# A change to a kernel

A Trainium2 kernel in raw Bass. Each change is traced through the code before it is run; then its result is given, and at the end why.

## The inputs

From the reference program:

~~~python
kernel_name = 'mk_adj_ffn_d1_adj_256_29fe9d'
_drawn_inputs = setup_inputs
def setup_inputs(seed: int = 0):
    np.random.seed(seed)
    _w = jnp.asarray
    def _rec_inputs():
        import jax
        import jax.numpy as jnp
        _gk = jax.random.key(seed)
        x = -0.0005207 + 1.001 * jax.random.normal(jax.random.fold_in(_gk, 1), (8192, 256), jnp.float32)
        _a = jax.random.bernoulli(jax.random.fold_in(_gk, 2), 0.000488281, (8192, 8192))
        adj = _a.astype(jnp.int32)
        return x, adj
    x, adj = _rec_inputs()
    def _L0_gnn_setup():
        import jax, jax.numpy as jnp
        import numpy as np
        ALPHA = 0.2
        MASK_VAL = -9000000000000000.0
        key = jax.random.key(seed)
        k1, k2, k3, k4 = jax.random.split(key, 4)
        N, Fin, Fout = (8192, 256, 256)
        h = jax.random.normal(k1, (N, Fin), dtype=jnp.float32)
        adj = jax.random.randint(k2, (N, N), 0, 2, dtype=jnp.int32)
        W = jax.random.normal(k3, (Fin, Fout), dtype=jnp.float32) * 0.06
        a = jax.random.normal(k4, (2 * Fout, 1), dtype=jnp.float32) * 0.06
        return {'h': h, 'adj': adj, 'W': W, 'a': a}
    _L0_gnn_all = _L0_gnn_setup()
    _L0_gnn_in = {k: v for k, v in _L0_gnn_all.items() if k in ('W', 'a', )}
    del _L0_gnn_all
    def _L0_ffn_setup():
        import jax, jax.numpy as jnp
        import numpy as np
        B, K, D = (512, 16, 256)
        E = 32
        H = int(D * 0.25)
        key = jax.random.key(seed)
        ks = jax.random.split(key, 7)
        d_rs = D ** (-0.5)
        h_rs = H ** (-0.5)
        x = jax.random.normal(ks[0], (B, K, D), dtype=jnp.float32)
        router_w = jax.random.uniform(ks[1], (E, D), jnp.float32, -d_rs, d_rs)
        router_b = jax.random.uniform(ks[2], (E,), jnp.float32, -d_rs, d_rs)
        W1 = jax.random.uniform(ks[3], (E, D, H), jnp.float32, -h_rs, h_rs)
        b1 = jax.random.uniform(ks[4], (E, H), jnp.float32, -h_rs, h_rs)
        W2 = jax.random.uniform(ks[5], (E, H, D), jnp.float32, -d_rs, d_rs)
        b2 = jax.random.uniform(ks[6], (E, D), jnp.float32, -d_rs, d_rs)
        return {'x': x, 'router_w': router_w, 'router_b': router_b, 'W1': W1, 'b1': b1, 'W2': W2, 'b2': b2}
    _L0_ffn_all = _L0_ffn_setup()
    _L0_ffn_in = {k: v for k, v in _L0_ffn_all.items() if k in ('router_w', 'router_b', 'W1', 'b1', 'W2', 'b2', )}
    del _L0_ffn_all
    return {
        "x": x,
        "adj": adj,
        "L0_gnn_W": _L0_gnn_in["W"],
        "L0_gnn_a": _L0_gnn_in["a"],
        "L0_ffn_router_w": _L0_ffn_in["router_w"],
        "L0_ffn_router_b": _L0_ffn_in["router_b"],
        "L0_ffn_W1": _L0_ffn_in["W1"],
        "L0_ffn_b1": _L0_ffn_in["b1"],
        "L0_ffn_W2": _L0_ffn_in["W2"],
        "L0_ffn_b2": _L0_ffn_in["b2"],
    }
def setup_inputs(seed=0):
    import zlib
    import numpy as np
    out = dict(_drawn_inputs(seed))
    spreads = {}
    factors = {'L0_ffn_b1': 6.415}
    for name, (base, spread) in spreads.items():
        noise = np.random.default_rng([zlib.crc32(name.encode()), seed]).standard_normal(out[name].shape)
        drawn = base * np.exp(spread * noise) if base else spread * noise
        out[name] = jnp.asarray(drawn.astype(out[name].dtype))
    for name, factor in factors.items():
        out[name] = (out[name] * factor).astype(out[name].dtype)
    return out
~~~

## The kernel

This version passes the check below. Parts that the changes do not touch are left out, as marked.

~~~python
import concourse.bass as bass
from concourse import mybir
from collections import namedtuple
from contextlib import ExitStack
P = 128
D = 256
DH = D // P
E = 32
H = 64
ROW = 260
Q = 4
TOP = 8
K = 16
KD = 5
KT = K - KD
GATHERS = KD + 1
RING = 12
STORES = 3
TAIL = 3
THIRDS = 3
# ... lines 21 to 23 left out
GROUP = 8
EPS = 1e-5
ALPHA = 0.2
# ... lines 27 to 32 stand in the diff
    bf16, f8 = mybir.dt.bfloat16, mybir.dt.float8e4
    ALU, ACT, AX = mybir.AluOpType, mybir.ActivationFunctionType, mybir.AxisListType
    N = x.shape[0]
    NS = N // P
    NG = NS // GROUP
    LAG = NG // 2
# ... lines 39 to 44 left out
    NONE_WORD = 0.9375 - 2 * DIGITS
# ... lines 46 to 51 stand in the diff
        def sb(name, shape, dt=f32):
            return ctx.enter_context(nc.sbuf_tensor(name, shape, dt))
        def ps(name, shape, dt=f32):
            return ctx.enter_context(nc.psum_tensor(name, shape, dt))
        def sem(name):
            return ctx.enter_context(nc.semaphore(name))
        ident = sb("ident", [P, P])
        ones_f = sb("ones_f", [P, P])
        ones_b = sb("ones_b", [P, P], bf16)
        before = sb("before", [P, P], bf16)
# ... lines 62 to 66 left out
        expert_no = sb("expert_no", [P, E])
        region_base = sb("region_base", [P, E])
        direction = sb("direction", [P, E])
        first_block = sb("first_block", [P, E])
        tokens = sb("tokens", [P, E])
# ... lines 72 to 79 left out
        part_no = sb("part_no", [P, 1])
        pad_row = sb("pad_row", [P, ROW])
# ... lines 82 to 90 left out
        w2_sb = x_flat[:, 0:E * D].rearrange("p (e n) -> p e n", e=E)
        w1_sb = x_flat[:, E * D:E * D + E * (DH * H + 1)].rearrange("p (e n) -> p e n", e=E)
# ... lines 93 to 97 left out
        diag = sb("diag", [P, 8, P])
# ... lines 99 to 136 left out
        G = [G_all[:, i * GROUP:i * GROUP + GATHERS, :] for i in range(2)]
# ... lines 138 to 144 left out
        rden = [sb(f"rden{i}", [P, 1]) for i in range(2)]
        table_rows_sb = [G_all[:, i * GROUP:(i + 1) * GROUP, :] for i in range(2)]
        hh = sb("hh", [P, D])
# ... lines 148 to 160 left out
        count = sb("count", [P, E])
# ... lines 162 to 165 left out
        nbi = sb("nbi", [P, E], i32)
        nbj = sb("nbj", [P, E], i32)
        cum = [sb(f"cum{i}", [P, E // 2 + E]) for i in range(3)]
        le = sb("le", [P, E])
# ... lines 170 to 175 stand in the diff
        scores = raw_all[:, 0:N].bitcast(f32)
        adj_block = sb("adj_block", [P, P], i32)
# ... lines 178 to 183 left out
        xb = [free[:, i * ROW:(i + 1) * ROW] for i in range(RING)]
        xr = [xb[i][:, 0:D] for i in range(2)]
        xnb = [sb(f"xnb{i}", [P, D]) for i in range(2)]
        xTb = [sb(f"xTb{i}", [P, DH, P]) for i in range(2)]
        w1_b = [sb(f"w1_b{i}", [P, H + P]) for i in range(2)]
        hT = [sb(f"hT{i}", [P, P]) for i in range(2)]
        yb = [free[:, RING * ROW + i * D:RING * ROW + (i + 1) * D] for i in range(STORES)]
        tok = [sb(f"tok{i}", [P, 1], u32) for i in range(STORES)]
        psF = [ps(f"psF{i}", [P, 512]) for i in range(2)]
        psW = [ps(f"psW{i}", [P, 512]) for i in range(2)]
        psO = [ps(f"psO{i}", [P, 512]) for i in range(2)]
        psT = ps("psT", [P, 512])
# ... lines 196 to 203 stand in the diff
        v_const = sem("v_const")
# ... lines 205 to 221 left out
        a_sg = sem("a_sg")
        v_top = sem("v_top")
# ... lines 224 to 238 left out
        null_out = sem("null_out")
# ... lines 240 to 242 left out
        pe_o = sem("pe_o")
        a_h = sem("a_h")
        v_post = sem("v_post")
        v_place = sem("v_place")
# ... lines 247 to 249 left out
        a_x2 = sem("a_x2")
        pe_lg = sem("pe_lg")
        pe_cum = sem("pe_cum")
        xr_in = [sem(f"xr_in{i}") for i in range(2)]
        sc_out = [sem(f"sc_out{i}") for i in range(2)]
# ... lines 255 to 257 left out
        d_wh = sem("d_wh")
# ... lines 259 to 264 stand in the diff
        xb_in = [sem(f"xb_in{i}") for i in range(RING)]
        v_xb = sem("v_xb")
        pe_xb = sem("pe_xb")
        a_xb = sem("a_xb")
        a_w1 = sem("a_w1")
        pe_h = sem("pe_h")
        a_hT = sem("a_hT")
        pe_y = sem("pe_y")
        v_y = sem("v_y")
        y_out = [sem(f"y_out{i}") for i in range(STORES)]
        VP = 8
        VE = 9
        VD = 12
        VS = 5
        VT = 4
# ... lines 280 to 297 left out
        def rounds_of_six(eng, step):
# ... lines 299 to 302 left out
            def loop(u0, u1):
                assert u0 % 2 == 0 and (u1 - u0) % 6 == 0
                with eng.Fori(0, (u1 - u0) // 6) as i:
                    for c in range(6):
                        turn, rest = divmod(u0 + first + c, THIRDS)
                        step(i * 6 + (u0 + c), c % 2, does(u0), (i * 2 + turn, rest))
            peeled(0, 4)
            loop(4, NS - LAG - 2)
            peeled(NS - LAG - 2, NS + 2)
        def half_place(strip, h):
            turn, rest = strip
            n = 2 * rest + h
            return n % THIRDS, turn * 2 + n // THIRDS
        def dense_strips(eng, step):
            with eng.Fori(0, NS // 2) as i:
                for par in range(2):
# ... lines 319 to 344 stand in the diff
        def _(sp):
# ... lines 346 to 366 left out
            def load_weights(part):
                if part == 0:
                    sp.wait_ge(v_post, W_STRIP * VP + 2 * VP + 3)
                    sp.nop(nofuse=True)
                    sp.dma_start(w2_sb[H:H + 1, :, :], b2.rearrange("(o e) n -> o e n", o=1)).then_inc(ffn_in, 16)
                    with nc.allow_non_contiguous_dma(reason="a small matrix, transposed"):
                        sp.dma_start(w1_sb[0:H, :, DH * H], b1.rearrange("e n -> n e")).then_inc(ffn_in, 16)
                quarter = E // LAG
                e = part * quarter
                sp.dma_start(w2_sb[0:H, e:e + quarter, :], W2[e:e + quarter].rearrange("e k n -> k e n")).then_inc(ffn_in, 16)
# ... lines 377 to 392 stand in the diff
            flag = sp.value_load(flag_i[0:1, 0:1], min_val=0, max_val=4 * P)
# ... lines 394 to 420 left out
            sp.wait_ge(null_out, 16)
            sp.nop(nofuse=True)
            sp.wait_ge(sc_out[0], 8 * NS)
# ... lines 424 to 434 stand in the diff
            pool.memset(ones_f[:, :], 1.0).then_inc(consts, 1)
            pool.memset(ones_b[:, :], 1.0).then_inc(consts, 1)
            pool.memset(ident[:, :], 0.0).then_inc(consts, 1)
# ... lines 438 to 528 left out
            def scatter(w, par):
                pool.wait_ge(v_place, w * VE + VE + VE)
                pool.nop(nofuse=True)
                pool.indirect_dma_start(
                    out=region[:, :], out_offset=bass.IndirectOffsetOnAxis(ap=posu[par][:, 0:1], axis=0),
                    in_=x1[par][:, :], in_offset=None, bounds_check=last_region_row, oob_is_err=False
                ).then_inc(sc_out[par], 16)
            def gather_tail(u, par):
# ... lines 537 to 542 stand in the diff
            def step(u, par, do):
                if do.fetch:
# ... lines 545 to 552 stand in the diff
            pool.wait_ge(v_flag, 6)
# ... lines 554 to 578 stand in the diff
        @block.scalar
        def _(act):
# ... lines 581 to 612 left out
            groups(act, group)
            def attention_sum(w, par):
                act.wait_ge(pe_o, w + 3)
                act.wait_ge(v_post, w * VP + VP + 2)
                act.activation(hh[:, :], psO[par][:, 0:D], ACT.Copy, scale=rden[par][:, 0:1]).then_inc(a_h, 1)
            def elu_exp(w):
                act.wait_ge(v_post, w * VP + 2 * VP + 1)
                act.activation(ex[:, :], um[:, :], ACT.Exp).then_inc(a_ex, 1)
            def transposes2(w):
# ... lines 622 to 627 left out
            def count_tail(u, par):
                act.wait_ge(pe_slot, u + 1)
                act.wait_ge(v_dec, u * VD + VD)
                with nc.allow_low_precision(reason="counts of at most 11 are exact"):
                    act.activation(tail_sign[par][:, :], keys[:, bass.ds(u, 1), KD:K].rearrange("p o k -> p (o k)"), ACT.Sign,
# ... lines 633 to 638 stand in the diff
                signs(LAG, 0, q, divmod(LAG, THIRDS))
            def step(u, par, do, strip):
                if do.post:
                    attention_sum(u - 1, 1 - par)
                if do.prepare:
# ... lines 644 to 649 stand in the diff
                    signs(u + LAG + 1, 1 - par, 1, strip)
                if do.attend:
# ... lines 652 to 657 stand in the diff
            rounds_of_six(act, step)
            act.wait_ge(v_flag, 6)
            flag = act.value_load(flag_i[0:1, 0:1], min_val=0, max_val=4 * P)
            with act.If(flag > 0):
                def dense(t, par):
                    with act.Fori(0, NS) as b:
                        act.wait_ge(d_v, t * DV_STRIP + NS * DV_A + 2 + b * 2 + 1)
                        act.activation(diag[:, 1, :], scores[:, bass.ds(b * P, P)], ACT.Exp, bias=nmx[:, 0:1],
                                       accum_out=dsum[:, bass.ds(b, 1)]).then_inc(d_a, 1)
                    act.wait_ge(d_v, (t + 1) * DV_STRIP + 1)
                    act.wait_ge(v_post, (t + NS) * VP + 2 * VP)
                    act.activation(hh[:, :], dacc[:, :], ACT.Copy, scale=rden[0][:, 0:1]).then_inc(a_h, 1)
                    elu_exp(t + NS)
# ... lines 671 to 694 stand in the diff
            v.sem_inc(v_xn, 2 * GROUP)
            v.sem_inc(v_top, Q)
# ... lines 697 to 1023 left out
            def flag_sum():
                v.wait_ge(pe_flag, 1)
                v.tensor_reduce(most_tail[:, :], psW[0][0:1, P:P + NS], AX.X, ALU.max).then_inc(v_flag, 1)
# ... lines 1027 to 1032 stand in the diff
                return (w - par) * 8
            def step(u, par, do):
                t, w, y = u + LAG, u - 1, u - 2
# ... lines 1036 to 1041 stand in the diff
                if do.decode:
# ... lines 1043 to 1081 left out
                if do.decode:
# ... lines 1083 to 1088 stand in the diff
                    place_argmax(y)
# ... lines 1090 to 1093 left out
                if do.place:
# ... lines 1095 to 1100 stand in the diff
                    flag_sum()
            rounds(v, step)
            n = 0
            def planned(ins):
                nonlocal n
# ... lines 1106 to 1116 stand in the diff
                v.wait_ge(v_plan, planned(v.tensor_copy(nbf[:, :], nbj[:, :])))
                src = 0
                for shift in (1, 2, 4, 8, 16):
                    dst = 2 if src == 1 else 1
                    v.wait_ge(v_plan, planned(v.tensor_tensor(sums[dst][:, :], sums[src][:, :], cum[src][:, margin - shift:margin - shift + E],
                                            ALU.add)))
                    src = dst
                v.wait_ge(v_plan, planned(v.tensor_scalar(le[:, :], sums[src][:, :], part_no[:, 0:1], None, ALU.is_le)))
                v.wait_ge(v_plan, planned(v.tensor_reduce(plan[:, 0:1], le[:, :], AX.X, ALU.add)))
                def pick(col, row, of):
                    v.wait_ge(v_plan, planned(v.tensor_tensor_reduce(out=le2[:, :], in0=row[:, :], in1=of[:, :], scale=1.0, scalar=0.0,
                                                   op0=ALU.mult, op1=ALU.add, accum_out=plan[:, col:col + 1])))
                pick(1, le, nbf)
# ... lines 1130 to 1136 stand in the diff
                v.wait_ge(v_plan, planned(v.tensor_tensor(plan[:, 2:3], plan[:, 2:3], plan[:, 7:8], ALU.subtract)))
                v.wait_ge(v_plan, planned(v.tensor_scalar(plan[:, 5:6], plan[:, 0:1], float(E), float(NULL_ROW), ALU.is_ge, ALU.mult)))
                v.wait_ge(v_plan, planned(v.tensor_tensor(plan[:, 2:3], plan[:, 2:3], plan[:, 3:4], ALU.mult)))
                v.wait_ge(v_plan, planned(v.tensor_tensor(plan[:, 4:5], plan[:, 4:5], plan[:, 5:6], ALU.add)))
                v.wait_ge(v_plan, planned(v.tensor_tensor(plan[:, 6:7], plan[:, 2:3], plan[:, 4:5], ALU.add)))
                assert n == done * PLAN_STEPS + PLAN_ROWS
                v.wait_ge(v_plan, planned(v.tensor_scalar(steps_f[:, 0:1], sums[src][0:1, E - 1:E], float(TAIL), None, ALU.add)))
                v.wait_ge(v_plan, planned(v.tensor_scalar(turn_of[:, :], expert_no[0:1, :], float(RING), steps_f[:, 0:1],
                                                          ALU.mult, ALU.is_lt)))
# ... lines 1146 to 1157 stand in the diff
                v.wait_ge(v_place, NS * VE + VE)
                v.tensor_copy(count[:, :], region_base[:, :])
                v.engine_nop().then_inc(d_v, 1)
                def dense(t, par):
                    A = t * DV_STRIP + 1
# ... lines 1163 to 1189 left out
                    v.wait_ge(d_v, at + 2 + 2 * NS)
                    v.tensor_reduce(den[:, :], dsum[:, :], AX.X, ALU.add)
                    v.drain()
# ... lines 1193 to 1213 stand in the diff
            pe.sem_inc(pe_wh, 2)
            pe.sem_inc(pe_o, 2)
# ... lines 1216 to 1305 left out
            def tail_scores(u, par):
# ... lines 1307 to 1310 left out
                pe.matmul(psW[1][:, 0:KT], to_row[par][:, :], slot_s[:, :], start=True, stop=True).then_inc(pe_row_s, 1)
            def tail_weights(u, par):
                pe.wait_ge(a_p, u + 1)
                pe.nop(nofuse=True)
                pe.matmul(psW[1][:, 0:KT], to_slot[par][:, :], pr[:, KD:K], start=True, stop=True).then_inc(pe_slot_p, 1)
            def weighted_sum(u, par):
                pe.wait_ge(v_diag, 3 * u + 1)
                pe.wait_ge(a_h, u + 1)
                pe.nop(nofuse=True)
                for k in range(KD):
                    pe.matmul(psO[par][:, 0:D], diag[:, k, :], G[par][:, k, 0:D], start=(k == 0), stop=False)
                pe.wait_ge(v_diag, 3 * u + 3)
                pe.matmul(psO[par][:, 0:D], diag[:, KD, :], G[par][:, KD, 0:D], start=False, stop=True).then_inc(pe_o, 1)
            def post_transposes(w):
                pe.wait_ge(v_post, w * VP + 2 * VP + 8)
                pe.wait_ge(a_x2, w + 1)
                pe.nop(nofuse=True)
                for h in range(DH):
                    mm = pe.transpose(psT[:, h * P:(h + 1) * P], xn2[:, h * P:(h + 1) * P], ident[:, :])
                mm.then_inc(pe_t2, 1)
            def logits(w):
                pe.wait_ge(v_place, w * VE + 7)
                pe.wait_ge(a_x2, w + 2)
                pe.nop(nofuse=True)
                for h in range(DH):
                    mm = pe.matmul(psL[:, 0:E], xT2[:, h, :], rw_t[:, h, :], start=(h == 0), stop=(h == DH - 1))
                mm.then_inc(pe_lg, 1)
            def ranks(w):
                pe.wait_ge(v_place, w * VE + VE + 5)
                pe.matmul(psC[:, 2 * E:3 * E], before[:, :], oh[:, :], start=True, stop=True)
                pe.matmul(psC[:, 3 * E:4 * E], ones_b[:, :], oh[:, :], start=True, stop=True).then_inc(pe_cum, 1)
            def flag_counts():
# ... lines 1343 to 1348 left out
                pe.matmul(psW[0][0:1, P:P + NS], ones_b[:, 0:1], tails[:, :], start=True, stop=True).then_inc(pe_flag, 1)
            pe.wait_ge(v_w, 3 * DH + 1)
# ... lines 1351 to 1357 stand in the diff
                    tail_ends(u + 2)
                if do.search:
                    fold(u + LAG, par, 0)
                if do.ahead:
                    keep_busy(u, par, 2)
                if do.attend:
                    tail_weights(u, par)
                if do.ahead:
                    keep_busy(u, par, 4)
                if do.attend:
                    weighted_sum(u, par)
                if do.place:
                    logits(u - 2)
                if do.search:
# ... lines 1372 to 1381 stand in the diff
                    flag_counts()
            rounds(pe, step)
# ... lines 1384 to 1392 left out
            with pe.If(flag > 0):
# ... lines 1394 to 1406 left out
# ... lines 1407 to 1432 stand in the diff
    import numpy as np
# ... lines 1434 to 1441 left out
    N = arrays["in_x"].shape[0]
# ... lines 1443 to 1447 left out
~~~

## The check

Each version is built for the chip and then run in the instruction-level simulator with its race detector on. The run must end, and the outputs must be finite and agree with the reference within bounds. A version can fail by a data race, a semaphore race, a deadlock, NaN or inf, wrong values, a read of memory that it has not written, or a refusal by the build. The simulator fills memory that was never written with NaN and refuses most reads of bytes that still belong to an earlier tile.

## Change 1, to the kernel above

~~~diff
--- before.py
+++ after.py
@@ -27,6 +27,8 @@
 MASK_VAL = -9000000000000000.0
 TINY = 1.0e-20
 NO_TOKEN = 1.0e6
+EARLY = 36
+Blocks = namedtuple("Blocks", "first plan psX psH psY")
 Does = namedtuple("Does", "ahead search decode attend fetch prepare post place")
 def gat_moe(nc, x, adj, gW, ga, rw, rb, W1, b1, W2, b2, out, table, region):
     f32, i32, u32 = mybir.dt.float32, mybir.dt.int32, mybir.dt.uint32
@@ -46,6 +48,10 @@
     SPAN = N + 2 * P
     BLOCKS = NS + E - 1
     NULL_ROW = E // 2 * SPAN
+    SNAP = NS - LAG - 1
+    CHUNKS = {(NS - LAG, 1): 5, (NS - LAG + 1, 0): 4, (NS - LAG + 1, 1): 4, (NS - LAG + 2, 0): 4, (NS - LAG + 2, 1): 4,
+              (NS - LAG + 3, 0): 4, (NS - LAG + 3, 1): 4, (NS, 0): 3, (NS, 1): 3, (NS + 1, 0): 2, (NS + 1, 1): 2}
+    assert EARLY % RING == 0 and EARLY % STORES == 0 and EARLY <= P and sum(CHUNKS.values()) == EARLY + TAIL
     assert RING % STORES == 0 and RING % 2 == 0 and TAIL % STORES == 0 and 2 * GROUP >= GROUP + GATHERS and BLOCKS // RING <= E and LAG % 2 == 0 and NS % (2 * GROUP) == 0 and NS >= LAG + 4 and 3 * RING <= BLOCKS <= P
     ctx = ExitStack()
     with ctx:
@@ -170,6 +176,10 @@
         le2 = sb("le2", [P, E])
         plan = sb("plan", [P, 8])
         plan_i = sb("plan_i", [1, 2 * P], i32)
+        early_i = sb("early_i", [1, 2 * P], i32)
+        base_rest = sb("base_rest", [P, E])
+        first_rest = sb("first_rest", [P, E])
+        done_e = sb("done_e", [P, E])
         steps_f = sb("steps_f", [1, 2])
         turn_of = sb("turn_of", [1, E])
         steps_i = sb("steps_i", [1, 2], i32)
@@ -196,8 +206,10 @@
         psL = ps("psL", [P, 512])
         psC = psL
         psXn = [psT, psO[0], psO[1]]
-        psX = [psF[0], psW[0]]
-        psH = [psL, psW[1]]
+        early = Blocks(first=0, plan=early_i, psX=[psF[0][:, 0:D], psF[0][:, D:2 * D]], psH=[psF[1][:, 0:P], psF[1][:, P:2 * P]],
+                       psY=[psF[1][:, D:2 * D], psW[1][:, D:2 * D]])
+        rest = Blocks(first=EARLY, plan=plan_i, psX=[psF[0][:, 0:D], psW[0][:, 0:D]], psH=[psL[:, 0:P], psW[1][:, 0:P]],
+                      psY=[psO[0][:, 0:D], psO[1][:, 0:D]])
         const_in = sem("const_in")
         ffn_in = sem("ffn_in")
         consts = sem("consts")
@@ -259,6 +271,8 @@
         d_v = sem("d_v")
         d_pe = sem("d_pe")
         d_a = sem("d_a")
+        v_early = sem("v_early")
+        pe_early = sem("pe_early")
         v_plan = sem("v_plan")
         pe_plan = sem("pe_plan")
         pad_out = sem("pad_out")
@@ -319,26 +333,33 @@
                     step(i * 2 + par, par)
         DV_A = 7
         DV_STRIP = NS * DV_A + 2 + NS * 2 + 1
+        EARLY_ROWS = 21
+        EARLY_STEPS = EARLY_ROWS + 8
         PLAN_ROWS = 24
         PLAN_STEPS = PLAN_ROWS + 7
         TURNS = BLOCKS // RING
+        def run_blocks(i, r, turn, of, stages):
+            for stage, lag in stages:
+                if not isinstance(i, int) or 0 <= i - lag < (EARLY if of is early else BLOCKS):
+                    stage(i - lag, (r - lag) % RING, of.first // RING + (turn if lag <= r else turn - 1), of)
+        def early_blocks(u, part, stages):
+            if isinstance(u, int) and (u, part) in CHUNKS:
+                i0 = sum(n for at, n in CHUNKS.items() if at < (u, part))
+                for i in range(i0, i0 + CHUNKS[u, part]):
+                    run_blocks(i, i % RING, i // RING, early, stages)
         def blocks_loop(eng, stages):
-            def step(i, r, turn):
-                for stage, lag in stages:
-                    if not isinstance(i, int) or 0 <= i - lag < BLOCKS:
-                        stage(i - lag, (r - lag) % RING, turn if lag <= r else turn - 1)
             eng.wait_ge(v_plan, PLAN_STEPS)
             eng.nop(nofuse=True)
             steps = eng.value_load(steps_i[0:1, 0:1], min_val=1, max_val=BLOCKS + TAIL)
             for r in range(RING):
-                step(r, r, 0)
+                run_blocks(r, r, 0, rest, stages)
             with eng.Fori(1, TURNS) as turn:
                 with eng.If(steps > turn * RING):
                     for r in range(RING):
-                        step(turn * RING + r, r, turn)
+                        run_blocks(turn * RING + r, r, turn, rest, stages)
             with eng.If(steps > TURNS * RING):
                 for i in range(TURNS * RING, BLOCKS + TAIL):
-                    step(i, i % RING, i // RING)
+                    run_blocks(i, i % RING, i // RING, rest, stages)
             return steps
         block = ctx.enter_context(nc.Block())
         @block.sync
@@ -377,16 +398,35 @@
                 for h in range(DH):
                     sp.dma_start(w1_sb[:, e:e + quarter, h * H:(h + 1) * H],
                                  W1[e:e + quarter, h * P:(h + 1) * P, :].rearrange("e p n -> p e n")).then_inc(ffn_in, 16)
-            def load_pads(part):
-                for e in range(part * E // LAG, (part + 1) * E // LAG):
-                    at = e // 2 * SPAN + e % 2 * (SPAN - P)
-                    sp.dma_start(region[at:at + P, :], pad_row[:, :]).then_inc(pad_out, 16)
+            def load_pad(e):
+                at = e // 2 * SPAN + e % 2 * (SPAN - P)
+                sp.dma_start(region[at:at + P, :], pad_row[:, :]).then_inc(pad_out, 16)
+            def load_block(n, r, turn, of):
+                row = sp.value_load(of.plan[0:1, bass.ds(n, 1)], min_val=0, max_val=NULL_ROW)
+                sp.wait_ge(v_y, n + (of.first + 1))
+                sp.nop(nofuse=True)
+                sp.dma_start(xb[r][:, :], region[bass.ds(row, P), :]).then_inc(xb_in[r], 16)
+            def load_early():
+                sp.wait_ge(v_early, EARLY_STEPS)
+                sp.nop(nofuse=True)
+                sp.wait_ge(a_sg, NS * Q)
+                sp.nop(nofuse=True)
+                sp.wait_ge(null_out, 16)
+                sp.nop(nofuse=True)
+                for par in range(2):
+                    sp.wait_ge(sc_out[par], 16 * ((SNAP - par) // 2))
+                    sp.nop(nofuse=True)
+                for i in range(EARLY):
+                    run_blocks(i, i % RING, i // RING, early, [(load_block, 0)])
+                    if i < E:
+                        load_pad(i)
             def step(u, par, do, strip):
                 if do.ahead:
                     load_strip(u + LAG + 1, strip)
-                if isinstance(u, int) and NS - LAG <= u < NS:
-                    load_weights(u - NS + LAG)
-                    load_pads(u - NS + LAG)
+                if isinstance(u, int) and u == SNAP:
+                    for part in range(LAG):
+                        load_weights(part)
+                    load_early()
             rounds_of_six(sp, step)
             sp.wait_ge(v_flag, 6)
             sp.nop(nofuse=True)
@@ -424,11 +464,6 @@
             sp.nop(nofuse=True)
             sp.wait_ge(sc_out[1], 8 * NS)
             sp.nop(nofuse=True)
-            def load_block(b, r, turn):
-                row = sp.value_load(plan_i[0:1, bass.ds(b, 1)], min_val=0, max_val=NULL_ROW)
-                sp.wait_ge(v_y, b + 1)
-                sp.nop(nofuse=True)
-                sp.dma_start(xb[r][:, :], region[bass.ds(row, P), :]).then_inc(xb_in[r], 16)
             blocks_loop(sp, [(load_block, 0)])
         @block.gpsimd
         def _(pool):
@@ -537,6 +572,13 @@
                 pool.wait_ge(v_tail_idx, u + 1)
                 pool.nop(nofuse=True)
                 gather(par, KD, GATHERS, gat)
+            def store_block(n, r, turn, of):
+                pool.wait_ge(v_y, n + (of.first + 1 + RING))
+                pool.nop(nofuse=True)
+                pool.indirect_dma_start(
+                    out=out[:, :], out_offset=bass.IndirectOffsetOnAxis(ap=tok[r % STORES][:, 0:1], axis=0),
+                    in_=yb[r % STORES][:, :], in_offset=None, bounds_check=last_row, oob_is_err=False
+                ).then_inc(y_out[r % STORES], 16)
             gather_waits(0, 0)
             gather(0, 0, KD, gat)
             gather_tail(0, 0)
@@ -545,8 +587,10 @@
                     gather_waits(u + 1, 1 - par)
                     gather(1 - par, 0, KD, gat)
                     gather_tail(u + 1, 1 - par)
+                early_blocks(u, 0, [(store_block, TAIL)])
                 if do.post:
                     inverse_std(u - 1, 1 - par)
+                early_blocks(u, 1, [(store_block, TAIL)])
                 if do.place:
                     scatter(u - 2, par)
             rounds(pool, step)
@@ -554,25 +598,21 @@
             pool.nop(nofuse=True)
             flag = pool.value_load(flag_i[0:1, 0:1], min_val=0, max_val=4 * P)
             with pool.If(flag > 0):
+                for k in range(STORES):
+                    pool.wait_ge(y_out[k], 16 * (EARLY // STORES))
+                    pool.nop(nofuse=True)
                 def dense(t, par):
                     inverse_std(t + NS, par)
                     scatter(t + NS, par)
                 dense_strips(pool, dense)
                 pool.wait_ge(v_plan, 2 * PLAN_STEPS)
-            def store_block(b, r, turn):
-                pool.wait_ge(v_y, b + 1 + RING)
-                pool.nop(nofuse=True)
-                pool.indirect_dma_start(
-                    out=out[:, :], out_offset=bass.IndirectOffsetOnAxis(ap=tok[r % STORES][:, 0:1], axis=0),
-                    in_=yb[r % STORES][:, :], in_offset=None, bounds_check=last_row, oob_is_err=False
-                ).then_inc(y_out[r % STORES], 16)
             steps = blocks_loop(pool, [(store_block, TAIL)])
             with pool.If(steps > TURNS * RING):
                 for k in range(STORES):
-                    pool.wait_ge(y_out[k], 16 * ((BLOCKS + STORES - 1 - k) // STORES))
+                    pool.wait_ge(y_out[k], 16 * ((EARLY + BLOCKS + STORES - 1 - k) // STORES))
                     pool.nop(nofuse=True)
             with pool.If(steps < TURNS * RING + 1):
-                rows_out = pool.value_load(steps_i[0:1, 1:2], min_val=16, max_val=16 * BLOCKS)
+                rows_out = pool.value_load(steps_i[0:1, 1:2], min_val=16, max_val=16 * (EARLY + BLOCKS))
                 for k in range(STORES):
                     pool.wait_ge(y_out[k], rows_out)
                     pool.nop(nofuse=True)
@@ -633,6 +673,21 @@
                                    accum_out=tails[:, bass.ds(u, 1)]).then_inc(a_tail, 1)
                 act.activation(tail_row[par][:, 0:KT], keys[:, bass.ds(u, 1), KD:K].rearrange("p o k -> p (o k)"),
                                ACT.Copy).then_inc(a_tail, 1)
+            def copy_xT(n, r, turn, of):
+                act.wait_ge(pe_xb, n + (of.first + 1))
+                act.activation(xTb[r % 2][:, :, :].rearrange("p h n -> p (h n)"), of.psX[r % 2], ACT.Copy).then_inc(a_xb, 1)
+            def copy_w1(n, r, turn, of):
+                e = act.value_load(of.plan[0:1, bass.ds(n + P, 1)], min_val=0, max_val=E - 1)
+                if not isinstance(n, int) or n + of.first >= 2:
+                    act.wait_ge(a_hT, n + (of.first - 1))
+                act.activation(w1_b[r % 2][:, 0:DH * H + 1], w1_sb[:, bass.ds(e, 1), :].rearrange("p o n -> p (o n)"),
+                               ACT.Copy).then_inc(a_w1, 1)
+            def hidden(n, r, turn, of):
+                act.wait_ge(pe_h, n + (of.first + 1))
+                act.wait_ge(a_w1, n + (of.first + 1))
+                act.activation(hT[r % 2][0:H, :], of.psH[r % 2][0:H, :], ACT.Relu,
+                               bias=w1_b[r % 2][0:H, DH * H:DH * H + 1]).then_inc(a_hT, 1)
+            stages = [(copy_xT, 1), (hidden, 2), (copy_w1, 0)]
             for u in range(2):
                 count_tail(u, u)
             for q in range(Q):
@@ -644,6 +699,7 @@
                     count_tail(u + 2, par)
                 if do.ahead:
                     signs(u + LAG + 1, 1 - par, 0, strip)
+                early_blocks(u, 0, stages)
                 if do.place:
                     transposes2(u - 2)
                 if do.ahead:
@@ -652,6 +708,11 @@
                     softmax_exp(u)
                 if do.post:
                     elu_exp(u - 1)
+                if isinstance(u, int) and u == SNAP + 1:
+                    act.wait_ge(ffn_in, 16 * (2 + 3 * LAG))
+                    act.wait_ge(v_early, EARLY_STEPS)
+                    act.nop(nofuse=True)
+                early_blocks(u, 1, stages)
                 if do.ahead:
                     signs(u + LAG + 1, 1 - par, 2, strip)
                     signs(u + LAG + 1, 1 - par, 3, strip)
@@ -671,24 +732,7 @@
                     transposes2(t + NS)
                 dense_strips(act, dense)
                 act.wait_ge(v_plan, 2 * PLAN_STEPS)
-            def copy_xT(b, r, turn):
-                act.wait_ge(pe_xb, b + 1)
-                act.activation(xTb[r % 2][:, :, :].rearrange("p h n -> p (h n)"), psX[r % 2][:, 0:D],
-                               ACT.Copy).then_inc(a_xb, 1)
-            def copy_w1(b, r, turn):
-                e = act.value_load(plan_i[0:1, bass.ds(b + P, 1)], min_val=0, max_val=E - 1)
-                if not isinstance(b, int) or b >= 2:
-                    act.wait_ge(a_hT, b - 1)
-                act.activation(w1_b[r % 2][:, 0:DH * H + 1], w1_sb[:, bass.ds(e, 1), :].rearrange("p o n -> p (o n)"),
-                               ACT.Copy).then_inc(a_w1, 1)
-            def hidden(b, r, turn):
-                act.wait_ge(pe_h, b + 1)
-                act.wait_ge(a_w1, b + 1)
-                act.activation(hT[r % 2][0:H, :], psH[r % 2][0:H, 0:P], ACT.Relu,
-                               bias=w1_b[r % 2][0:H, DH * H:DH * H + 1]).then_inc(a_hT, 1)
-            act.wait_ge(ffn_in, 16 * (2 + 3 * LAG))
-            act.wait_ge(v_plan, PLAN_STEPS)
-            blocks_loop(act, [(copy_xT, 1), (hidden, 2), (copy_w1, 0)])
+            blocks_loop(act, stages)
         @block.vector
         def _(v):
             v.sem_inc(v_wh, 2)
@@ -1027,6 +1071,70 @@
                 v.wait_ge(v_flag, 5)
                 v.scalar_tensor_tensor(out=flag_i[0:1, 0:1], in0=most_tail[:, :], scalar=float(P), in1=psW[0][0:1, 2 * P:2 * P + 1],
                                        op0=ALU.is_gt, op1=ALU.add).then_inc(v_flag, 1)
+            def block_norm(n, r, turn, of):
+                v.wait_ge(xb_in[r], turn * 16 + 16)
+                if not isinstance(n, int) or n + of.first >= 2:
+                    v.wait_ge(pe_xb, n + (of.first - 1))
+                v.tensor_scalar(xnb[r % 2][:, :], xb[r][:, 0:D], xb[r][:, D:D + 1], xb[r][:, D + 1:D + 2],
+                                ALU.subtract, ALU.mult).then_inc(v_xb, 1)
+            def block_rows(n, r, turn, of):
+                v.wait_ge(pe_y, n + (of.first + 1))
+                if not isinstance(n, int) or n + of.first >= STORES:
+                    v.wait_ge(y_out[r % STORES], turn * (16 * RING // STORES) + r // STORES * 16)
+                v.tensor_copy(tok[r % STORES][:, :], xb[r][:, D + 2:D + 3])
+                v.scalar_tensor_tensor(out=yb[r % STORES][:, :], in0=of.psY[r % 2], scalar=0.0, in1=xb[r][:, 0:D],
+                                       op0=ALU.max, op1=ALU.add).then_inc(v_y, 1)
+            stages = [(block_norm, 0), (block_rows, 3)]
+            m = 0
+            def planned_early(ins):
+                nonlocal m
+                m += 1
+                ins.then_inc(v_early, 1)
+                return m
+            def early_plan():
+                margin = E // 2
+                sums = [c[:, margin:margin + E] for c in cum]
+                nbf = sums[0]
+                v.wait_ge(v_place, (SNAP - 2) * VE + VE + 7)
+                v.wait_ge(v_early, planned_early(v.tensor_tensor(tokens[:, :], count[:, :], region_base[:, :], ALU.subtract)))
+                v.wait_ge(v_early, planned_early(v.tensor_tensor(nbi[:, :], tokens[:, :], direction[:, :], ALU.mult)))
+                v.wait_ge(v_early, planned_early(v.tensor_scalar(nbj[:, :], nbi[:, :], 7, None, ALU.arith_shift_right)))
+                v.wait_ge(v_early, planned_early(v.tensor_copy(nbf[:, :], nbj[:, :])))
+                src = 0
+                for shift in (1, 2, 4, 8, 16):
+                    dst = 2 if src == 1 else 1
+                    v.wait_ge(v_early, planned_early(v.tensor_tensor(sums[dst][:, :], sums[src][:, :],
+                                                                     cum[src][:, margin - shift:margin - shift + E], ALU.add)))
+                    src = dst
+                v.wait_ge(v_early, planned_early(v.tensor_scalar(le[:, :], sums[src][:, :], part_no[:, 0:1], None, ALU.is_le)))
+                v.wait_ge(v_early, planned_early(v.tensor_reduce(plan[:, 0:1], le[:, :], AX.X, ALU.add)))
+                def pick(col, row, of):
+                    v.wait_ge(v_early, planned_early(v.tensor_tensor_reduce(out=le2[:, :], in0=row[:, :], in1=of[:, :], scale=1.0,
+                                                     scalar=0.0, op0=ALU.mult, op1=ALU.add, accum_out=plan[:, col:col + 1])))
+                pick(1, le, nbf)
+                v.wait_ge(v_early, planned_early(v.tensor_scalar(plan[:, 2:3], plan[:, 1:2], part_no[:, 0:1], -float(P),
+                                                                 ALU.subtract, ALU.mult)))
+                v.wait_ge(v_early, planned_early(v.tensor_scalar(le[:, :], expert_no[:, :], plan[:, 0:1], None, ALU.is_equal)))
+                pick(3, le, direction)
+                pick(4, le, first_block)
+                v.wait_ge(v_early, planned_early(v.tensor_scalar(plan[:, 5:6], plan[:, 0:1], float(E), float(NULL_ROW),
+                                                                 ALU.is_ge, ALU.mult)))
+                v.wait_ge(v_early, planned_early(v.tensor_tensor(plan[:, 2:3], plan[:, 2:3], plan[:, 3:4], ALU.mult)))
+                v.wait_ge(v_early, planned_early(v.tensor_tensor(plan[:, 4:5], plan[:, 4:5], plan[:, 5:6], ALU.add)))
+                v.wait_ge(v_early, planned_early(v.tensor_tensor(plan[:, 6:7], plan[:, 2:3], plan[:, 4:5], ALU.add)))
+                v.wait_ge(v_early, planned_early(v.tensor_tensor(done_e[:, :], nbf[:, :], sums[src][:, :], ALU.subtract)))
+                assert m == EARLY_ROWS
+                v.wait_ge(v_early, planned_early(v.tensor_scalar(done_e[:, :], done_e[:, :], float(EARLY), 0.0, ALU.add, ALU.max)))
+                v.wait_ge(v_early, planned_early(v.tensor_tensor(done_e[:, :], done_e[:, :], nbf[:, :], ALU.min)))
+                v.wait_ge(v_early, planned_early(v.tensor_scalar(done_e[:, :], done_e[:, :], float(P), None, ALU.mult)))
+                v.wait_ge(v_early, planned_early(v.tensor_tensor(done_e[:, :], done_e[:, :], direction[:, :], ALU.mult)))
+                v.wait_ge(v_early, planned_early(v.tensor_tensor(base_rest[:, :], region_base[:, :], done_e[:, :], ALU.add)))
+                v.wait_ge(v_early, planned_early(v.tensor_tensor(first_rest[:, :], first_block[:, :], done_e[:, :], ALU.add)))
+                v.wait_ge(pe_early, 1)
+                v.wait_ge(v_early, planned_early(v.tensor_copy(early_i[:, 0:P], psT[0:1, D:D + P])))
+                v.wait_ge(v_early, planned_early(v.tensor_scalar(early_i[:, P:2 * P], psT[0:1, D + P:D + 2 * P], float(E - 1), None,
+                                                                 ALU.min)))
+                assert m == EARLY_STEPS
             def half_up(u, par):
                 return (u - par) * 8 + 16
             def half_done(w, par):
@@ -1036,6 +1144,7 @@
                 if do.fetch:
                     indices(u + 1, 1 - par)
                     rows_of_slots(u + 1, 1 - par)
+                early_blocks(u, 0, stages)
                 if do.attend:
                     slot_scores(u, par, half_up(u, par) * GATHERS)
                     penalties(u)
@@ -1083,6 +1192,7 @@
                     decode_keep(t - 1)
                 if do.prepare:
                     slots_of_rows(u + 2, par)
+                early_blocks(u, 1, stages)
                 if do.place:
                     place_logits(y)
                     place_best(y)
@@ -1095,6 +1205,8 @@
                     place_ranks(y)
                     place_pick(y)
                     place_position(y, par)
+                if isinstance(u, int) and u == SNAP:
+                    early_plan()
                 if isinstance(u, int) and u == NS - 1:
                     flag_parts()
                 if isinstance(u, int) and u == NS:
@@ -1106,11 +1218,11 @@
                 n += 1
                 ins.then_inc(v_plan, 1)
                 return n
-            def make_plan(done):
+            def make_plan(done, base, first):
                 margin = E // 2
                 sums = [c[:, margin:margin + E] for c in cum]
                 nbf = sums[0]
-                v.wait_ge(v_plan, planned(v.tensor_tensor(tokens[:, :], count[:, :], region_base[:, :], ALU.subtract)))
+                v.wait_ge(v_plan, planned(v.tensor_tensor(tokens[:, :], count[:, :], base[:, :], ALU.subtract)))
                 v.wait_ge(v_plan, planned(v.tensor_tensor(tokens[:, :], tokens[:, :], direction[:, :], ALU.mult)))
                 v.wait_ge(v_plan, planned(v.tensor_scalar(nbi[:, :], tokens[:, :], float(P - 1), None, ALU.add)))
                 v.wait_ge(v_plan, planned(v.tensor_scalar(nbj[:, :], nbi[:, :], 7, None, ALU.arith_shift_right)))
@@ -1130,7 +1242,7 @@
                 v.wait_ge(v_plan, planned(v.tensor_scalar(plan[:, 2:3], plan[:, 1:2], part_no[:, 0:1], -float(P), ALU.subtract, ALU.mult)))
                 v.wait_ge(v_plan, planned(v.tensor_scalar(le[:, :], expert_no[:, :], plan[:, 0:1], None, ALU.is_equal)))
                 pick(3, le, direction)
-                pick(4, le, first_block)
+                pick(4, le, first)
                 v.wait_ge(v_plan, planned(v.scalar_tensor_tensor(out=lead[:, :], in0=nbf[:, :], scalar=float(P), in1=tokens[:, :],
                                                                  op0=ALU.mult, op1=ALU.subtract)))
                 pick(7, le, lead)
@@ -1146,12 +1258,12 @@
                 v.wait_ge(v_plan, planned(v.tensor_reduce(steps_f[:, 1:2], turn_of[:, 0:TURNS], AX.X, ALU.add)))
                 v.wait_ge(v_plan, planned(v.tensor_copy(steps_i[:, 0:1], steps_f[:, 0:1])))
                 v.wait_ge(v_plan, planned(v.tensor_scalar(steps_i[:, 1:2], steps_f[:, 1:2], 16.0 * RING / STORES,
-                                                          -16.0 * TAIL / STORES, ALU.mult, ALU.add)))
+                                                          16.0 * (EARLY - TAIL) / STORES, ALU.mult, ALU.add)))
                 v.wait_ge(pe_plan, done + 1)
                 v.wait_ge(v_plan, planned(v.tensor_copy(plan_i[:, 0:P], psC[0:1, 0:P])))
                 v.wait_ge(v_plan, planned(v.tensor_scalar(plan_i[:, P:2 * P], psC[0:1, P:2 * P], float(E - 1), None, ALU.min)))
                 assert n == done * PLAN_STEPS + PLAN_STEPS
-            make_plan(0)
+            make_plan(0, base_rest, first_rest)
             v.wait_ge(v_flag, 6)
             flag = v.value_load(flag_i[0:1, 0:1], min_val=0, max_val=4 * P)
             with v.If(flag > 0):
@@ -1193,21 +1305,8 @@
                     v.reciprocal(rden[0][:, :], den[:, :]).then_inc(d_v, 1)
                     post_all(t + NS, par, half_up(t, par), half_done(t, par) + 8 * NS, t)
                 dense_strips(v, dense)
-                make_plan(1)
-            def block_norm(b, r, turn):
-                v.wait_ge(xb_in[r], turn * 16 + 16)
-                if not isinstance(b, int) or b >= 2:
-                    v.wait_ge(pe_xb, b - 1)
-                v.tensor_scalar(xnb[r % 2][:, :], xb[r][:, 0:D], xb[r][:, D:D + 1], xb[r][:, D + 1:D + 2],
-                                ALU.subtract, ALU.mult).then_inc(v_xb, 1)
-            def block_rows(b, r, turn):
-                v.wait_ge(pe_y, b + 1)
-                if not isinstance(b, int) or b >= STORES:
-                    v.wait_ge(y_out[r % STORES], turn * (16 * RING // STORES) + r // STORES * 16)
-                v.tensor_copy(tok[r % STORES][:, :], xb[r][:, D + 2:D + 3])
-                v.scalar_tensor_tensor(out=yb[r % STORES][:, :], in0=psO[r % 2][:, 0:D], scalar=0.0, in1=xb[r][:, 0:D],
-                                       op0=ALU.max, op1=ALU.add).then_inc(v_y, 1)
-            blocks_loop(v, [(block_norm, 0), (block_rows, 3)])
+                make_plan(1, region_base, first_block)
+            blocks_loop(v, stages)
         @block.tensor
         def _(pe):
             pe.sem_inc(pe_xT, 2)
@@ -1351,7 +1450,33 @@
             for u in range(2):
                 tail_ends(u)
                 tail_slots(u, u)
+            def early_rows():
+                pe.wait_ge(v_early, EARLY_ROWS)
+                pe.nop(nofuse=True)
+                for j, col in ((0, 6), (1, 0)):
+                    mm = pe.matmul(psT[0:1, D + j * P:D + (j + 1) * P], plan[:, col:col + 1], ident[:, :], start=True, stop=True)
+                mm.then_inc(pe_early, 1)
+            def block_transposes(n, r, turn, of):
+                pe.wait_ge(v_xb, n + (of.first + 1))
+                for h in range(DH):
+                    mm = pe.transpose(of.psX[r % 2][:, h * P:(h + 1) * P], xnb[r % 2][:, h * P:(h + 1) * P], ident[:, :])
+                mm.then_inc(pe_xb, 1)
+            def block_hidden(n, r, turn, of):
+                pe.wait_ge(a_xb, n + (of.first + 1))
+                for h in range(DH):
+                    mm = pe.matmul(of.psH[r % 2], w1_b[r % 2][:, h * H:h * H + P], xTb[r % 2][:, h, :],
+                                   start=(h == 0), stop=(h == DH - 1))
+                mm.then_inc(pe_h, 1)
+            def block_output(n, r, turn, of):
+                e = pe.value_load(of.plan[0:1, bass.ds(n + P, 1)], min_val=0, max_val=E - 1)
+                pe.wait_ge(a_hT, n + (of.first + 1))
+                pe.wait_ge(v_y, n + (of.first + RING - 1))
+                pe.nop(nofuse=True)
+                pe.matmul(of.psY[r % 2], hT[r % 2][:, :], w2_sb[:, bass.ds(e, 1), :].rearrange("p o n -> p (o n)"),
+                          start=True, stop=True).then_inc(pe_y, 1)
+            stages = [(block_transposes, 1), (block_hidden, 2), (block_output, 3)]
             def step(u, par, do):
+                early_blocks(u, 0, stages)
                 if do.attend:
                     tail_scores(u, par)
                 if do.prepare:
@@ -1372,10 +1497,18 @@
                     fold(u + LAG, par, 1)
                 if do.prepare:
                     tail_slots(u + 2, par)
+                if isinstance(u, int) and u == SNAP + 1:
+                    pe.wait_ge(v_top, NS * Q + Q)
+                    pe.wait_ge(ffn_in, 16 * (2 + 3 * LAG))
+                    pe.wait_ge(v_early, EARLY_STEPS)
+                    pe.nop(nofuse=True)
+                early_blocks(u, 1, stages)
                 if do.place:
                     ranks(u - 2)
                 if do.post:
                     post_transposes(u - 1)
+                if isinstance(u, int) and u == SNAP:
+                    early_rows()
                 if do.ahead:
                     keep_busy(u + 1, 1 - par, 9)
                 if isinstance(u, int) and u == NS:
@@ -1407,26 +1540,7 @@
                 dense_strips(pe, dense)
                 plan_rows(1)
                 pe.wait_ge(v_plan, 2 * PLAN_STEPS)
-            def block_transposes(b, r, turn):
-                pe.wait_ge(v_xb, b + 1)
-                for h in range(DH):
-                    mm = pe.transpose(psX[r % 2][:, h * P:(h + 1) * P], xnb[r % 2][:, h * P:(h + 1) * P], ident[:, :])
-                mm.then_inc(pe_xb, 1)
-            def block_hidden(b, r, turn):
-                pe.wait_ge(a_xb, b + 1)
-                for h in range(DH):
-                    mm = pe.matmul(psH[r % 2][:, 0:P], w1_b[r % 2][:, h * H:h * H + P], xTb[r % 2][:, h, :],
-                                   start=(h == 0), stop=(h == DH - 1))
-                mm.then_inc(pe_h, 1)
-            def block_output(b, r, turn):
-                e = pe.value_load(plan_i[0:1, bass.ds(b + P, 1)], min_val=0, max_val=E - 1)
-                pe.wait_ge(a_hT, b + 1)
-                pe.wait_ge(v_y, b + RING - 1)
-                pe.nop(nofuse=True)
-                pe.matmul(psO[r % 2][:, 0:D], hT[r % 2][:, :], w2_sb[:, bass.ds(e, 1), :].rearrange("p o n -> p (o n)"),
-                          start=True, stop=True).then_inc(pe_y, 1)
-            pe.wait_ge(ffn_in, 16 * (2 + 3 * LAG))
-            blocks_loop(pe, [(block_transposes, 1), (block_hidden, 2), (block_output, 3)])
+            blocks_loop(pe, stages)
 _INS = ["x", "adj", "L0_gnn_W", "L0_gnn_a", "L0_ffn_router_w", "L0_ffn_router_b",
         "L0_ffn_W1", "L0_ffn_b1", "L0_ffn_W2", "L0_ffn_b2"]
 def kernel(**inputs):
~~~

### Trace

1. Hunks in diff order.
 - Constants: `EARLY`, `Blocks`, `SNAP`, `CHUNKS`.
 - SBUF: `early_i`, `base_rest`, `first_rest`, `done_e`, about 2.4 KiB a partition at the padded size of `[1, 2 * P]`.
 - PSUM views: `early` puts both psX in bank psF[0], both psH and psY[0] in bank psF[1], and psY[1] in the upper half of psW[1]. `rest` keeps separate banks.
 - Semaphores `v_early`, `pe_early`; helpers `run_blocks`, `early_blocks`.
 - SP: weights, pads and early loads move to u == SNAP.
 - Pool: early stores, y_out waits in the dense branch, new final counts.
 - ACT, DVE and PE: block stages run inside the strip steps, with waits at SNAP + 1 on ACT and PE. DVE adds `early_plan`; `make_plan` takes base and first. PE adds `early_rows` into psT columns 256 to 511.

2. Numbers. N = 8192 gives NS = 64, NG = 8, LAG = 4, SNAP = 59, BLOCKS = 95. CHUNKS sums to 5 + 6*4 + 2*3 + 2*2 = 39 = EARLY + TAIL. EARLY = 36 divides by 12 and 3, so the assertion holds. `rounds_of_six` peels 58 to 65, so u = 59 is an int on SP and ACT.

3. Does the snapshot match the scatter waits? DVE step 59 places y = 57, so count covers strips 0 to 57. `sc_out` waits are 16*((59-0)//2) = 464 and 16*(58//2) = 464, or 29 scatters of each parity. Later scatters go beyond those counts in region, each expert in its own direction. Only full blocks (shift by 7) are taken, so rows written by strips 58 to 63 lie outside them. Pads occupy `at:at + P`; the passing kernel already wrote them beside scatters. Fewer than 36 full blocks gives expert E, with NULL_ROW, after the `null_out` wait. Closed.

4. Do ring counts continue? For early n = 0, r = 0, turn 0: `xb_in[0]` waits 16. For rest n = 0 the turn is 36//12 = 3: the wait is 64, after three loads brought 48. `y_out` at rest r = 0 waits 3*64 = 192 = 16*12, and early stored 12 per slot. `v_y` for rest load 0 waits 37, against a preset that must supply the first RING loads; 25 blocks done suffice. Final count: turns*64 + 16*33/3, which is 16*(36 + 12*turns - 3)/3. Closed.

5. Is a row written twice in `out`? The rest plan subtracts lead, so an expert's first rest block may repeat rows already done early. The values are the same. Expert 0's repeat is some 36 blocks later. A cut expert's rest block comes behind the lower-numbered experts' remaining blocks. `y_out` waits order stores three apart. No wrong value follows.

6. Can the engines block each other? PE (61,0) with i = 6 needs a_xb 5, from ACT (61,0) at i = 5. ACT runs `count_tail(63)` first, waiting pe_slot 64, while PE's tail_slots(63) comes after its early part. In the prologue ACT calls count_tail(0) with pe_slot 1 before PE can use tail_row, so pe_slot must be preset for double buffering. Its preset is left out. With 2, the wait needs tail_slots(61), issued at PE step 59. SP has no `load_strip` after u = 58. PE's v_top wait of 260 is met by searches ending at u = 60. No cycle is visible.

7. Operands. psF is free of searches by `v_top, NS * Q + Q`; `ffn_in` is waited before w1_sb and w2_sb are read. `early_i` is written from psT after `pe_early` 1, and readers wait EARLY_STEPS = 29. The early plan counts 4 + 5 + 2 + 1 + 1 + 1 + 2 + 5 = 21 rows, then 6 + 2. `w1_b` columns 129 to 191 have their initial writer left out, as before.

8. Are accesses to one PSUM bank ordered? The Trainium skill's PSUM page says two engines in one bank and quadrant at the same time collide, even at disjoint columns, and that ordering must be by bank. Early psX halves both sit in psF[0]. PE iteration i issues `block_transposes(i-1)`, `block_hidden(i-2)`, `block_output(i-3)`. Take i = 3: transposes(2) writes psF[0][:, 0:256]; ACT copy_xT(1) reads psF[0][:, 256:512]. Transposes(2) waits v_xb 3. `block_norm(2)` waits pe_xb 1, meaning only transposes(0). PE's preceding hidden(0) waited a_xb 1, which is copy_xT(0). Copy_xT(1) is awaited only by hidden(1), issued after transposes(2). Nothing orders that ACT read against that PE write.

9. The same question for psF[1]. ACT `hidden(n)` reads psH columns 0 to 255, DVE `block_rows` of an even n reads columns 256 to 511, and PE writes other columns. `block_rows(0)` waits pe_y 1. PE then does transposes(3) and hidden(2), the latter writing psF[1][:, 0:128] after a_xb 3, with no wait on v_y. So a DVE read and a PE write share the bank unordered. For odd n, psW[1][:, 256:512] shares with tail_scores at columns 0 to 10.

10. psT. `early_rows` writes columns 256 to 511 right after `post_transposes(58)`, waiting only v_early 21. ACT `transposes2(58)`, whose body is left out, is the consumer of that transpose, and nothing in `early_rows` waits a_x2. By contrast `logits` waits `w * VE + 7`, past the place steps that consume psC in the bank it shares: the existing code appears ordered by bank. The removed psX/psH definitions also used four distinct banks.

11. Weighing. Counts, plan and ring arithmetic close. What stays open is bank sharing in steps 8 to 10: every early block repeats it, with ACT and PE on psF[0] and DVE, ACT and PE on psF[1]. Bytes are disjoint, so a checker comparing bytes only would be satisfied; one that goes by bank would report it near the first early blocks, or at early_rows. The forecast is a PSUM bank conflict, with real doubt about the granularity.

Verdict before the run: it fails with a data race (chance of passing: 48 in 100).

### Result

The version failed with a data race.

~~~text
PsumBankConflict: PSUM bank conflict (core 0): PE WRITE(psT) and the earlier Activation READ(psT) both use PSUM bank 6, partitions 0-31, and nothing orders them: the earlier instruction is Activation instruction #944 and engine PE is only synchronized with Activation instructions through #940.
Prior Instruction I-3827 : ACT Activation wait:S[pe_lg]>=59 out=[dt.float32@xT2_set:[[256, 128], [1, 256]]] in=[dt.float32@psT_set:[[512, 128], [1, 256]], 0, 1, 0] func=ActivationFunctionType.Copy  update:S[a_x2]++1
Current Instruction I-10674 :  PE Matmult out=[dt.float32@psT_set+256:[[512, 1], [1, 128]]] in=[dt.float32@ident_set:[[128, 128], [1, 128]], dt.float32@plan_set+6:[[8, 128], [1, 1]]] start_tensor_calc=True stop_tensor_calc=True tile_size=(128, 32) tile_position=(0, 0) 
  Fi
~~~

## Trying a fix

Step 10 found this: the PE write is `early_rows` into `psT`, bank 6; Activation #944, counted by `a_x2`, reads it, while PE is synchronized only through #940. A repair must order by bank, here and for the `early` tiles of steps 8 and 9, reads by two engines included.

~~~diff
--- before.py
+++ after.py
@@ -207,6 +207,6 @@
         psC = psL
         psXn = [psT, psO[0], psO[1]]
-        early = Blocks(first=0, plan=early_i, psX=[psF[0][:, 0:D], psF[0][:, D:2 * D]], psH=[psF[1][:, 0:P], psF[1][:, P:2 * P]],
-                       psY=[psF[1][:, D:2 * D], psW[1][:, D:2 * D]])
+        early = Blocks(first=0, plan=early_i, psX=[psF[0][:, 0:D], psF[0][:, 0:D]], psH=[psF[0][:, D:D + P], psF[0][:, D + P:2 * D]],
+                       psY=[psF[1][:, 0:D], psF[1][:, D:2 * D]])
         rest = Blocks(first=EARLY, plan=plan_i, psX=[psF[0][:, 0:D], psW[0][:, 0:D]], psH=[psL[:, 0:P], psW[1][:, 0:P]],
                       psY=[psO[0][:, 0:D], psO[1][:, 0:D]])
@@ -1452,4 +1452,5 @@
                 tail_slots(u, u)
             def early_rows():
+                pe.wait_ge(a_x2, SNAP + 1)
                 pe.wait_ge(v_early, EARLY_ROWS)
                 pe.nop(nofuse=True)
@@ -1459,9 +1460,20 @@
             def block_transposes(n, r, turn, of):
                 pe.wait_ge(v_xb, n + (of.first + 1))
+                if of is early and n >= 1:
+                    pe.wait_ge(a_xb, n)
+                    if n >= 2:
+                        pe.wait_ge(a_hT, n - 1)
+                    pe.nop(nofuse=True)
                 for h in range(DH):
                     mm = pe.transpose(of.psX[r % 2][:, h * P:(h + 1) * P], xnb[r % 2][:, h * P:(h + 1) * P], ident[:, :])
                 mm.then_inc(pe_xb, 1)
             def block_hidden(n, r, turn, of):
-                pe.wait_ge(a_xb, n + (of.first + 1))
+                if of is early:
+                    pe.wait_ge(a_xb, min(n + 2, EARLY))
+                    if n >= 1:
+                        pe.wait_ge(a_hT, n)
+                    pe.nop(nofuse=True)
+                else:
+                    pe.wait_ge(a_xb, n + (of.first + 1))
                 for h in range(DH):
                     mm = pe.matmul(of.psH[r % 2], w1_b[r % 2][:, h * H:h * H + P], xTb[r % 2][:, h, :],
@@ -1471,5 +1483,5 @@
                 e = pe.value_load(of.plan[0:1, bass.ds(n + P, 1)], min_val=0, max_val=E - 1)
                 pe.wait_ge(a_hT, n + (of.first + 1))
-                pe.wait_ge(v_y, n + (of.first + RING - 1))
+                pe.wait_ge(v_y, n + (of.first + RING - (0 if of is early else 1)))
                 pe.nop(nofuse=True)
                 pe.matmul(of.psY[r % 2], hT[r % 2][:, :], w2_sb[:, bass.ds(e, 1), :].rearrange("p o n -> p (o n)"),
~~~

`a_x2` at 60 covers `transposes2(58)`, which comes before every early block on ACT, so no cycle appears. Bank psF[0] now has only ACT as reader and psF[1] only DVE; PE waits for each read before its next write there. The waits reach no later chunk than the old ones. Left-out presets, other users of psF and a fault hidden in the snapshot loads remain the risks, so the odds are only somewhat better than even. Chance of passing: 62 in 100.

The patched version passed the check.

The pass bears out the psT repair; it was not run on a chip. The `a_x2` wait rests on a preset in left-out lines. The `early` waits and bank moves also order the sharing of steps 8 and 9, but no run tested them alone. They give up double buffering of psX and some overlap of PE with ACT and DVE. "only ACT as reader" holds for the early blocks; searches very likely read psF before, closed by `v_top`.

## Why change 1 failed

The rule is in the message and in the Trainium skill's PSUM page: two engines on one bank and quadrant at the same time collide, even in disjoint columns, with status 1004 and mostly wrong reads. On a chip the harm comes whenever the accesses overlap. Before the change psT was safe because each `post_transposes(w)` waits `a_x2, w + 1`, and no other PE write in the printed lines followed it before the ACT read.

The trace in hindsight. Step 10 decided it, leaning on a left-out body.

Step 1 is false in "about 2.4 KiB": 1024 + 3 * 128 = 1408 bytes, about 1.4 KiB.

The result settles the doubt of step 11: for two engines in PSUM the checker goes by bank and quadrant, not by bytes. Step 6 rested on a guessed pe_slot preset; the patched version keeps that order and ends, so no deadlock lies there.

The sharing of steps 8 and 9 follows from the printed lines but was never reported. In the patched version psX and psH share psF[0], which PE writes only after ACT's reads, and psY has psF[1], which PE writes only after DVE's.

To carry over. When a new PE output is put into free columns of a PSUM bank already in use, list every other engine's access to that bank and quadrant and find the wait that orders each one, the consumer of the matmul or transpose issued just before included. Do the same for the instruction that reads the new output, since reads by two engines collide as well.
